# A change to a kernel

A Trainium2 kernel in raw Bass. Each change is traced through the code before it is run; then its result is given, and at the end why.

## The inputs

From the reference program:

~~~python
kernel_name = 'mk_conv_attn_hybrid_d2_conv_nhwc256_r4_6891e7'
~~~

The reference program's inputs, by name, type and shape:

~~~text
x: float32 [32, 16, 16, 64]
L0_conv_w_q: float32 [1, 1, 64, 256]
L0_conv_w_k: float32 [1, 1, 64, 256]
L0_conv_w_v: float32 [1, 1, 64, 256]
L0_conv_w_local: float32 [3, 3, 256, 256]
L0_conv_b_local: float32 [256]
L0_conv_w_out: float32 [1, 1, 256, 64]
L0_conv_b_out: float32 [64]
L1_attn_gamma: float32 [64]
L1_attn_beta: float32 [64]
L1_attn_Wq: float32 [64, 256]
L1_attn_Wk: float32 [64, 256]
L1_attn_Wv: float32 [64, 256]
L1_attn_Wg: float32 [64, 256]
L1_attn_bg: float32 [256]
L1_attn_Wo: float32 [256, 64]
L1_attn_bo: float32 [64]
L1_ffn_router_w: float32 [8, 64]
L1_ffn_w1: float32 [8, 682, 64]
L1_ffn_w2: float32 [8, 64, 682]
L1_ffn_w3: float32 [8, 682, 64]
~~~

## The kernel

This version passes the check below. Parts that the changes do not touch are left out, as marked.

~~~python
from contextlib import ExitStack
import concourse.bass as bass
from concourse import mybir
F32 = mybir.dt.float32
F32R = mybir.dt.float32r
ALU = mybir.AluOpType
ACT = mybir.ActivationFunctionType
AX = mybir.AxisListType
P = 128
BATCH, SIDE, C = 32, 16, 64
L = SIDE * SIDE
TOK = BATCH * L
# ... lines 13 to 19 left out
class Steps:
    def __init__(self, engine, sem, per=0):
        self.engine, self.sem, self.per = engine, sem, per
        self.base, self.n = 0, 0
    def round(self, i):
        assert self.per == 0 or self.n in (0, self.per), (self.n, self.per)
        self.base, self.n = i * self.per, 0
# ... lines 27 to 29 left out
    def settle(self):
        self.engine.wait_ge(self.sem, self.base + self.n)
    def then(self, ins):
        self.did(ins)
        self.settle()
class Shared:
    pass
def allocate(nc, ctx):
    def sb(name, shape, dt=F32):
        return ctx.enter_context(nc.sbuf_tensor(name, shape, dt))
    s = Shared()
    s.ident = sb("ident", [P, P])
    s.x1 = sb("residual", [P, TILES, C])
    s.mean_of_group = sb("mean_of_group", [P, P])
    s.fold = sb("fold", [P, C])
    return s
def constants(nc, s, sem):
    done, filled = sem("constants_done"), sem("constants_filled")
    with nc.Block() as block:
        @block.gpsimd
        def _(eng):
            eng.memset(s.ident[:, :], 0.0).then_inc(filled, 1)
            eng.wait_ge(filled, 1)
            eng.affine_select(out=s.ident[:, :], in_=s.ident[:, :], compare_op=ALU.not_equal, fill=1.0,
                              base=0, pattern=[[-1, P]], channel_multiplier=1).then_inc(done, 1)
            eng.memset(s.mean_of_group[:, :], 1.0 / (2 * L)).then_inc(done, 1)
            eng.memset(s.fold[:, :], 0.0).then_inc(filled, 1)
            for half in range(2):
                eng.wait_ge(filled, 2 + half)
                eng.affine_select(out=s.fold[:, :], in_=s.fold[:, :], compare_op=ALU.not_equal, fill=1.0,
                                  base=-half * C, pattern=[[-1, C]], channel_multiplier=1).then_inc(filled, 1)
            eng.wait_ge(filled, 4)
            eng.wait_ge(done, 2)
def conv_weights(nc, ctx, s, a, sem):
    def sb(name, shape, dt=F32):
        return ctx.enter_context(nc.sbuf_tensor(name, shape, dt))
    s.score_w = sb("score_w", [P, 2, 2, C])
    s.value_w = sb("value_w", [P, 2, 2, 2, C])
    s.tap_w = sb("tap_w", [P, TAPS, 2, C], F32R)
    s.conv_bias = sb("conv_bias", [P, 1])
    with ExitStack() as own:
        def tmp(name, shape, dt=F32):
            return own.enter_context(nc.sbuf_tensor(name, shape, dt))
# ... lines 73 to 88 left out
        with nc.Block() as block:
# ... lines 90 to 157 left out
            def _(eng):
# ... lines 159 to 164 left out
                eng.tensor_tensor(s.conv_bias[0:C, :], psB[0:C, 1, 256:257], b_out[:, :], ALU.add).then_inc(dve_did, 1)
# ... lines 166 to 169 left out
def group_norm(nc, s, sem):
    with ExitStack() as own:
        def tmp(name, shape, dt=F32):
            return own.enter_context(nc.sbuf_tensor(name, shape, dt))
# ... lines 174 to 187 left out
        def spread(t):
            return t[:, :, :].unsqueeze(3).to_broadcast([P, BATCH, groups, 2])
        with nc.Block() as block:
            @block.tensor
            def _(eng):
                eng.wait_ge(x_in, 16 * 2 * WIN)
                for k, t in enumerate((x, sq)):
                    for q in range(PARTS):
                        if k == 1:
                            eng.wait_ge(squares, 1)
                        for h in range(2):
                            first = 2 * q * per + h
                            last = eng.matmul(ps[:, k, q, :], s.mean_of_group[:, :], t[:, first:2 * (q + 1) * per:2, :],
# ... lines 201 to 209 left out
            def _(eng):
                mine = Steps(eng, dve_did)
                for q in range(PARTS):
                    eng.wait_ge(sums, q + 1)
                    mine.did(eng.tensor_reduce(mean[:, q * per:(q + 1) * per, :],
                                               ps[:, 0, q, :].rearrange("p (b g e) -> p b g e", g=groups, e=2), AX.X, ALU.add))
# ... lines 216 to 219 left out
                for q in range(PARTS):
                    eng.wait_ge(sums, PARTS + q + 1)
                    mine.did(eng.tensor_reduce(var[:, q * per:(q + 1) * per, :],
                                               ps[:, 1, q, :].rearrange("p (b g e) -> p b g e", g=groups, e=2), AX.X, ALU.add))
                mine.settle()
                eng.tensor_scalar(var[:, :, :], var[:, :, :], 1e-5, None, ALU.add).then_inc(var_ready, 1)
# ... lines 226 to 228 left out
                for h in range(2):
                    eng.tensor_tensor(half(s.xn, h), half(x, h), spread(rstd), ALU.mult).then_inc(normed, 1)
def newton(eng, mine, y, v, t):
    mine.then(eng.tensor_tensor(t, y, y, ALU.mult))
    mine.then(eng.tensor_tensor(t, t, v, ALU.mult))
    mine.then(eng.tensor_scalar(t, t, -0.5, 1.5, ALU.mult, ALU.add))
    mine.then(eng.tensor_tensor(y, y, t, ALU.mult))
def conv_attention(nc, s, a, sem):
    with ExitStack() as own:
        def tmp(name, shape, dt=F32):
            return own.enter_context(nc.sbuf_tensor(name, shape, dt))
# ... lines 240 to 273 left out
        def there(n):
            return sym(n) or 0 <= n < BATCH
        def rows(half):
            return slice(half * C, (half + 1) * C)
        with nc.Block() as block:
            @block.sync
            def _(eng):
# ... lines 281 to 283 left out
                def stage(n, par):
                    wait(eng, turned_n, n - 1)
                    eng.dma_start(staged[par][:, :, :], s.xn[:, bass.ds(2 * n, 2), :]).then_inc(staged_n[par], 16)
# ... lines 287 to 293 left out
            def _(eng):
# ... lines 295 to 302 left out
                def padded(n, par):
                    eng.wait_ge(xw_n, n + 1)
                    wait(eng, conv_n, n - 1)
                    for t in range(2):
                        eng.tensor_tensor(interior(par, t), squares(par, t),
                                          one[:, 0:1].unsqueeze(2).unsqueeze(3).to_broadcast([P, WIN, 2, WIN]), ALU.mult).then_inc(hi_n, 1)
# ... lines 309 to 312 left out
                def normalize(n, e):
# ... lines 314 to 316 left out
                    eng.tensor_tensor(probs[e][:, :, :], shifted[e][:, :, :],
                                      rden[e][:, :].unsqueeze(2).to_broadcast([P, HEADS, WTOK]), ALU.mult).then_inc(prob_n, 1)
# ... lines 319 to 410 left out
            def _(eng):
# ... lines 412 to 431 left out
                def evict(n):
                    eng.wait_ge(o_n, n + 1)
                    eng.activation(s.conv[:, bass.ds(n * L, L)], ps_c[:, 0:L], ACT.Identity, bias=s.conv_bias[:, 0:1]).then_inc(evict_n, 1)
# ... lines 435 to 454 left out
            def _(eng):
# ... lines 456 to 465 left out
                def maximum(n, e):
                    eng.wait_ge(s_n, n + 1)
                    eng.tensor_reduce(mx[e][:, :], scores(e), AX.X, ALU.max).then_inc(max_n, 1)
                def shift(n, e):
                    eng.wait_ge(max_n, 2 * n + e + 1)
                    wait(eng, prob_n, 2 * n + e - 1)
                    eng.tensor_tensor(shifted[e][:, :, :], scores(e),
                                      mx[e][:, :].unsqueeze(2).to_broadcast([P, HEADS, WTOK]), ALU.subtract).then_inc(sub_n, 1)
                def sums(n, e):
                    eng.wait_ge(exp_n, 2 * n + e + 1)
                    eng.tensor_reduce(den[e][:, :], shifted[e][:, :, :], AX.X, ALU.add).then_inc(den_n, 1)
# ... lines 477 to 495 left out
def axial_weights(nc, s, a, sem):
    with ExitStack() as own:
        def tmp(name, shape, dt=F32):
            return own.enter_context(nc.sbuf_tensor(name, shape, dt))
        raw = tmp("proj_raw", [P, 4, HC])
        loads, kept, scaled, split_n = sem("proj_loads"), sem("kept_loads"), sem("proj_scaled"), sem("proj_split")
        with nc.Block() as block:
# ... lines 503 to 520 left out
            def _(eng):
                eng.wait_ge(loads, 16 * 8)
                eng.tensor_scalar(raw[:, 0, :], raw[:, 0, :], D ** -0.5 * L ** -0.5, None, ALU.mult).then_inc(scaled, 1)
# ... lines 524 to 532 left out
def sym(n):
    return not isinstance(n, int)
def wait(eng, semaphore, n):
    if sym(n) or n > 0:
        eng.wait_ge(semaphore, n)
# ... lines 538 to 543 left out
def ln_center(eng, mine, b, center_n):
    mine.then(eng.tensor_reduce(b.sum[:, :], b.x[:, :, :], AX.X, ALU.add))
    mine.then(eng.tensor_scalar(b.sum[:, :], b.sum[:, :], 1.0 / C, None, ALU.mult))
    eng.tensor_tensor(b.xc[:, :, :], b.x[:, :, :], b.sum[:, :].unsqueeze(2).to_broadcast([P, PAIR, C]), ALU.subtract).then_inc(center_n, 1)
def ln_variance(eng, mine, b, sq_n, sq_wait, var_n):
    eng.wait_ge(sq_n, sq_wait)
    mine.then(eng.tensor_reduce(b.var[:, :], b.sq[:, :, :], AX.X, ALU.add))
    eps = 1e-5
    eng.tensor_scalar(b.var[:, :], b.var[:, :], (1 + eps) / C, eps * eps, ALU.mult, ALU.add).then_inc(var_n, 1)
def ln_scale(eng, mine, b, roots_n, root_wait, center_n):
# ... lines 554 to 557 left out
    mine.then(eng.tensor_tensor(b.xc[:, :, :], b.xc[:, :, :], b.rstd[:, :].unsqueeze(2).to_broadcast([P, PAIR, C]), ALU.mult))
# ... lines 559 to 566 left out
def axial_scores(nc, s, sem):
    with ExitStack() as own:
        def tmp(name, shape, dt=F32):
            return own.enter_context(nc.sbuf_tensor(name, shape, dt))
# ... lines 571 to 598 left out
        with nc.Block() as block:
            @block.gpsimd
            def _(eng):
# ... lines 602 to 605 left out
                def keep(m):
                    eng.wait_ge(res_n, m + 1)
                    eng.tensor_copy(s.x1[:, bass.ds(m * PAIR, PAIR), :], b.x[:, :, :]).then_inc(kept_n, 1)
                def body(m, par, half, norms, projects):
                    if norms:
                        wait(eng, f_n, m - 1)
                        eng.tensor_copy(staged[par][:, :, :], by_position[:, bass.ds(4 * PAIR * m, 4 * PAIR), :]).then_inc(staged_n, 1)
                    if projects:
                        keep(m - 1)
# ... lines 615 to 631 left out
            def _(eng):
# ... lines 633 to 648 left out
                def project(g):
# ... lines 650 to 652 left out
                    for m in range(4):
                        for k in range(2):
                            last = eng.matmul(ps_qk[m][:, :], s.proj[k][:, m // 2, (m % 2) * P:(m % 2 + 1) * P],
                                              s.xt[:, bass.ds(g * GTOK, GTOK)], start=(k == 0), stop=(k == 1))
# ... lines 657 to 665 left out
                def body(m, par, half, norms, projects):
# ... lines 667 to 671 left out
                    if sym(m) or m >= 3:
# ... lines 673 to 684 left out
            def _(eng):
# ... lines 686 to 691 left out
                def body(m, par, half, norms, projects):
                    if projects:
                        for j in range(2):
                            eng.wait_ge(x_n, 2 * m - 1 + j)
                            eng.activation(s.xt[:, bass.ds((2 * m - 2 + j) * GTOK, GTOK)], ps_x[j][:, :], ACT.Copy).then_inc(xt_n, 1)
# ... lines 697 to 714 left out
            def _(eng):
# ... lines 716 to 721 left out
                def body(m, par, half, norms, projects):
# ... lines 723 to 725 left out
                    if norms:
# ... lines 727 to 729 left out
                        eng.tensor_tensor(b.x[:, :, :], s.x1[:, bass.ds(m * PAIR, PAIR), :],
                                          ps_f[:, :].rearrange("p (t c) -> p t c", t=PAIR), ALU.add).then_inc(res_n, 1)
# ... lines 732 to 742 left out
                    if norms:
                        mine.then(eng.tensor_tensor(b.xc[:, :, :], b.xc[:, :, :], s.gamma[:, :].unsqueeze(1).to_broadcast(wide), ALU.mult))
                        eng.tensor_tensor(b.xc[:, :, :], b.xc[:, :, :], s.beta[:, :].unsqueeze(1).to_broadcast(wide), ALU.add).then_inc(z_n, 1)
# ... lines 746 to 757 left out
                mine.then(eng.tensor_reduce(top[:, :], att[:, :, :], AX.X, ALU.max))
                eng.tensor_tensor(att[:, :, :], att[:, :, :], top[:, :].unsqueeze(2).to_broadcast([P, 2, BATCH]), ALU.subtract).then_inc(top_n, 1)
                eng.wait_ge(exp_n, 1)
                mine.then(eng.tensor_reduce(den[:, :], att[:, :, :], AX.X, ALU.add))
                mine.then(eng.reciprocal(top[:, :], den[:, :]))
                mine.then(eng.tensor_tensor(att[:, :, :], att[:, :, :], top[:, :].unsqueeze(2).to_broadcast([P, 2, BATCH]), ALU.mult))
# ... lines 764 to 769 left out
def axial_values(nc, s, sem):
    with ExitStack() as own:
        def tmp(name, shape, dt=F32):
            return own.enter_context(nc.sbuf_tensor(name, shape, dt))
# ... lines 774 to 792 left out
        with nc.Block() as block:
            @block.gpsimd
            def _(eng):
                def body(g, par):
                    wait(eng, g_n, 2 * (g - par))
                    eng.tensor_copy(xs[par][:, :], s.xt[:, bass.ds(g * GTOK, GTOK)].bitcast(F32)).then_inc(xs_n, 1)
                by_groups(eng, body)
            @block.tensor
            def _(eng):
# ... lines 802 to 840 left out
                def body(m, par, this, before):
                    if this:
                        values(m, par)
                    if before:
# ... lines 845 to 848 left out
                    if before:
# ... lines 850 to 852 left out
            def _(eng):
                def body(g, par, this, before):
# ... lines 855 to 867 left out
            def _(eng):
                def body(g, par, this, before):
# ... lines 870 to 875 left out
                    if before:
                        for m in range(2):
                            eng.wait_ge(t_n, 2 * g + m - 1)
                            eng.wait_ge(g_c, 2 * g + m - 1)
                            eng.tensor_tensor(og[1 - par][:, m, :], ps_t[m][:, :], gate[1 - par][:, m, :], ALU.mult).then_inc(og_n, 1)
                        eng.wait_ge(r_n, g)
                        wait(eng, res_n, g - 1)
                        eng.tensor_tensor(biased[:, :, :], ps_r[:, 0:GROUP * C].rearrange("p (t c) -> p t c", c=C),
                                          s.bo[:, :].unsqueeze(1).to_broadcast([P, GROUP, C]), ALU.add).then_inc(biased_n, 1)
                        eng.wait_ge(biased_n, g)
                        tiles = s.x1[:, bass.ds((g - 1) * GROUP, GROUP), :]
                        eng.tensor_tensor(tiles, tiles, biased[:, :, :], ALU.add).then_inc(res_n, 1)
                rounds(eng, body)
EXPERTS, HID = 8, 682
HCHUNK, HCHUNKS = 114, 6
HPAD = HCHUNK * HCHUNKS
PAIRS_OF_CHUNKS = HCHUNKS // 2
SLOT = 512
FTILES = 2 * TOK // SLOT + EXPERTS - 1
SLOTS = FTILES * SLOT
EXPERT_ROWS = TOK // SLOT
R = SLOT // P
ROW = C + 2
def expert_weights(nc, s, a, sem):
    with ExitStack() as own:
        def tmp(name, shape, dt=F32):
            return own.enter_context(nc.sbuf_tensor(name, shape, dt))
        w13 = [tmp(f"w13_in{i}", [HCHUNK, HCHUNKS, 2, C]) for i in range(2)]
# ... lines 904 to 909 left out
        HALF = HCHUNKS // 2
        with nc.Block() as block:
            @block.gpsimd
            def _(eng):
                for i in range(2):
                    eng.memset(w13[i][:, HCHUNKS - 1], 0.0).then_inc(zeroed, 1)
                    eng.memset(w2[i][:, HID:HPAD], 0.0).then_inc(zeroed, 1)
                for t in range(TILES):
                    for k in range(2):
                        eng.indirect_dma_start(s.slot_x[:, :], bass.IndirectOffsetOnAxis(s.slot[k][:, t:t + 1], 0),
# ... lines 920 to 922 left out
            def _(eng):
                eng.wait_ge(zeroed, 4)
                whole = (HCHUNKS - 1) * HCHUNK
                for e in range(EXPERTS):
# ... lines 927 to 929 left out
                    for m, name in enumerate(("w1", "w3")):
                        w = a[f"L1_ffn_{name}"][e]
                        eng.dma_start(w13[i][:, 0:HCHUNKS - 1, m, :], w[0:whole, :].rearrange("(k p) c -> p k c", p=HCHUNK)).then_inc(in_n[i], 16)
                        eng.dma_start(w13[i][0:HID - whole, HCHUNKS - 1, m, :], w[whole:HID, :]).then_inc(in_n[i], 16)
                    eng.dma_start(w2[i][:, 0:HID], a["L1_ffn_w2"][e]).then_inc(in_n[i], 16)
            @block.tensor
            def _(eng):
                for e in range(EXPERTS):
# ... lines 938 to 948 left out
                    for k in range(HCHUNKS):
# ... lines 950 to 952 left out
            def _(eng):
                for e in range(EXPERTS):
# ... lines 955 to 958 left out
                    eng.activation(s.w2[:, e, :, :], ps_2[i][0:HCHUNK, 0:HCHUNKS * C].rearrange("p (k c) -> p k c", c=C),
                                   ACT.Copy).then_inc(w2_n, 1)
            @block.vector
            def _(eng):
                for e in range(EXPERTS):
                    eng.wait_ge(turned, 3 * e + 2)
                    eng.tensor_copy(s.w13[:, e, HALF * HCHUNK:HPAD], ps[1][e % 2][:, 0:HALF * HCHUNK]).then_inc(second_n, 1)
def route(nc, s, a, sem):
    with ExitStack() as own:
        def tmp(name, shape, dt=F32):
            return own.enter_context(nc.sbuf_tensor(name, shape, dt))
        mean, var, rstd, root = (tmp(f"rt_{n}", [P, TILES]) for n in ("mean", "var", "rstd", "root_of_var"))
        sq = [tmp(f"rt_sq{i}", [P, QTILES, C]) for i in range(2)]
        hl = [tmp(f"rt_hl{i}", [P, QTILES, P]) for i in range(2)]
        xt = [tmp(f"rt_xt{i}", [P, GTOK]) for i in range(2)]
        probs, work = tmp("rt_probs", [P, TILES, EXPERTS]), tmp("rt_work", [P, TILES, EXPERTS])
        pick = [tmp(f"rt_pick{k}", [P, TILES, EXPERTS]) for k in range(2)]
        number = tmp("rt_number", [P, EXPERTS])
        best = [tmp(f"rt_best{k}", [P, TILES]) for k in range(2)]
        small = tmp("rt_small", [P, TILES])
        before, ones = tmp("rt_before", [P, P]), tmp("rt_ones", [P, P])
        total, ahead = tmp("rt_total", [P, EXPERTS, TILES]), tmp("rt_ahead", [P, EXPERTS, TILES])
        one_row = tmp("rt_one_row", [P, TILES])
        step = tmp("rt_step", [P, EXPERT_ROWS])
        over = tmp("rt_over", [P, EXPERTS, EXPERT_ROWS])
        count, end, start = tmp("rt_count", [P, EXPERTS]), tmp("rt_end", [P, EXPERTS]), tmp("rt_start", [P, EXPERTS])
        slot_f = tmp("rt_slot_f", [P, TILES])
# ... lines 986 to 991 stand in the diff
        center_n, sq_n, var_n, root_n, z_n, hi_n, lo_n, x_n, xt_n, l_n, twin_n = (
            sem(f"rt_{n}") for n in ("center", "sq", "var", "root", "z", "hi", "lo", "x", "xt", "logit", "second_rows"))
        const_n, max_n, exp_n, picked_n, ranked_n, slots_n, zero_n = (
            sem(f"rt_{n}") for n in ("const", "max", "exp", "picked", "ranked", "slots", "zero_slots"))
        rw_n = sem("rt_router_loads")
        filled_n, ids_n = sem("rt_filled"), sem("rt_ids")
        blank = tmp("rt_blank", [P, R, ROW])
        def quarter(q):
            return slice(q * QTILES, (q + 1) * QTILES)
        with nc.Block() as block:
            @block.sync
            def _(eng):
                for half in range(2):
                    eng.dma_start(s.router[half * C:(half + 1) * C, :], a["L1_ffn_router_w"].rearrange("e c -> c e"),
                                  allow_slow_non_contiguous=True).then_inc(rw_n, 16)
                eng.wait_ge(filled_n, 2)
                eng.dma_start(s.slot_x[:, :].rearrange("(k p r) c -> p k (r c)", p=P, r=R),
                              blank[:, :, :].rearrange("p r c -> p (r c)").unsqueeze(1).to_broadcast([P, FTILES, R * ROW])).then_inc(zero_n, 16)
# ... lines 1010 to 1012 left out
                eng.dma_start(s.summed[TOK:TOK + SLOT, :].rearrange("(p r) c -> p r c", p=P), blank[:, :, 0:C]).then_inc(zero_n, 16)
                eng.wait_ge(zero_n, 16 * 6)
            @block.gpsimd
            def _(eng):
                eng.memset(blank[:, :, :], 0.0).then_inc(filled_n, 1)
                eng.wait_ge(filled_n, 1)
                for q in range(4):
                    wait(eng, ids_n, q)
                    eng.iota(s.rows[0][q * BATCH:(q + 1) * BATCH, :, C + 1].bitcast(mybir.dt.int32), pattern=[[4, TILES]], base=q,
                             channel_multiplier=L).then_inc(ids_n, 1)
                eng.wait_ge(ids_n, 4)
                eng.tensor_copy(s.rows[1][:, :, C + 1].bitcast(mybir.dt.int32), s.rows[0][:, :, C + 1].bitcast(mybir.dt.int32)).then_inc(ids_n, 1)
                eng.wait_ge(filled_n, 1)
                eng.iota(blank[:, :, C + 1].bitcast(mybir.dt.int32), pattern=[[1, R]], base=TOK, channel_multiplier=R).then_inc(filled_n, 1)
                eng.memset(ones[:, :], 1.0).then_inc(const_n, 1)
                eng.memset(one_row[:, :], 1.0).then_inc(const_n, 1)
                eng.wait_ge(const_n, 2)
                eng.affine_select(out=before[:, :], in_=ones[:, :], compare_op=ALU.is_gt, fill=0.0, base=0,
                                  pattern=[[1, P]], channel_multiplier=-1).then_inc(const_n, 1)
                for t, n, by in ((number, EXPERTS, 1), (step, EXPERT_ROWS, SLOT), (tile_no, FTILES, 1)):
                    eng.iota(t[:, :], pattern=[[by, n]], base=0, channel_multiplier=0,
                             allow_small_or_imprecise_dtypes=True).then_inc(const_n, 1)
                eng.wait_ge(ids_n, 5)
            @block.tensor
            def _(eng):
                eng.wait_ge(rw_n, 32)
                def logits(g):
                    eng.wait_ge(xt_n, g + 1)
                    for t in range(GROUP):
                        tile = g * GROUP + t
                        last = eng.matmul(ps_l[:, tile * EXPERTS:(tile + 1) * EXPERTS], xt[g % 2][:, t * P:(t + 1) * P], s.router[:, :],
                                          start=True, stop=True)
                    last.then_inc(l_n, 1)
                for g in range(GROUPS):
                    q, place = divmod(g, QTILES // GROUP)
                    if place == 0:
                        eng.wait_ge(hi_n, q + 1)
                        eng.wait_ge(lo_n, q + 1)
                    wait(eng, xt_n, g - 1)
                    for t in range(GROUP):
                        last = eng.transpose(ps_x[g % 2][:, t * P:(t + 1) * P], hl[q % 2][:, place * GROUP + t, :], s.ident[:, :])
                    last.then_inc(x_n, 1)
# ... lines 1055 to 1060 left out
                eng.matmul(ps_p[:, :], before[:, :], chosen, start=True, stop=True)
                eng.matmul(ps_c[:, :], ones[:, :], chosen, start=True, stop=True).then_inc(ranked_n, 1)
            @block.scalar
            def _(eng):
                def square(q):
                    wait(eng, var_n, q - 1)
                    eng.wait_ge(center_n, q + 1)
                    eng.activation(sq[q % 2][:, :, :], s.rows[0][:, quarter(q), 0:C], ACT.Square).then_inc(sq_n, 1)
# ... lines 1069 to 1075 left out
                for q in range(QUARTERS):
# ... lines 1077 to 1079 left out
                    eng.activation(root[:, quarter(q)], var[:, quarter(q)], ACT.Sqrt).then_inc(root_n, 1)
# ... lines 1081 to 1086 left out
                    eng.activation(hl[q % 2][:, :, 0:C].bitcast(F32R), s.rows[0][:, quarter(q), 0:C], ACT.Copy).then_inc(hi_n, 1)
                    eng.activation(s.rows[1][:, quarter(q), 0:C], s.rows[0][:, quarter(q), 0:C], ACT.Copy).then_inc(twin_n, 1)
# ... lines 1089 to 1097 left out
            def _(eng):
                mine = Steps(eng, sem("rt_norm_dve"))
                def over_channels(t, q):
                    return t[:, quarter(q)].unsqueeze(2).to_broadcast([P, QTILES, C])
                def center(q):
                    x, m = s.x1[:, quarter(q), :], mean[:, quarter(q)]
                    mine.then(eng.tensor_reduce(m, x, AX.X, ALU.add))
                    mine.then(eng.tensor_scalar(m, m, 1.0 / C, None, ALU.mult))
                    eng.tensor_tensor(s.rows[0][:, quarter(q), 0:C], x, over_channels(mean, q), ALU.subtract).then_inc(center_n, 1)
                center(0)
                center(1)
                for q in range(QUARTERS):
                    v, r, t = var[:, quarter(q)], rstd[:, quarter(q)], root[:, quarter(q)]
                    eng.wait_ge(sq_n, q + 1)
                    mine.then(eng.tensor_reduce(v, sq[q % 2][:, :, :], AX.X, ALU.add))
                    eng.tensor_scalar(v, v, 1.0 / C, 1e-5, ALU.mult, ALU.add).then_inc(var_n, 1)
# ... lines 1114 to 1118 left out
                    eng.tensor_tensor(s.rows[0][:, quarter(q), 0:C], s.rows[0][:, quarter(q), 0:C], over_channels(rstd, q),
                                      ALU.mult).then_inc(z_n, 1)
                    eng.wait_ge(hi_n, q + 1)
                    eng.tensor_tensor(hl[q % 2][:, :, C:2 * C], s.rows[0][:, quarter(q), 0:C], hl[q % 2][:, :, 0:C],
                                      ALU.subtract).then_inc(lo_n, 1)
                logits = ps_l[:, :].rearrange("p (t e) -> p t e", e=EXPERTS)
                wide = [P, TILES, EXPERTS]
                mine = Steps(eng, sem("rt_pick_dve"))
                def over_experts(t):
                    return t[:, :].unsqueeze(2).to_broadcast(wide)
                def over_tokens(t):
                    return t[:, :].unsqueeze(1).to_broadcast(wide)
                eng.wait_ge(l_n, GROUPS)
                eng.wait_ge(const_n, 6)
                mine.then(eng.tensor_reduce(small[:, :], logits, AX.X, ALU.max))
                eng.tensor_tensor(work[:, :, :], logits, over_experts(small), ALU.subtract).then_inc(max_n, 1)
                eng.wait_ge(exp_n, 1)
                mine.then(eng.tensor_reduce(small[:, :], work[:, :, :], AX.X, ALU.add))
                mine.then(eng.reciprocal(small[:, :], small[:, :]))
                mine.then(eng.tensor_tensor(probs[:, :, :], work[:, :, :], over_experts(small), ALU.mult))
                for k in range(2):
                    mine.then(eng.tensor_reduce(best[k][:, :], probs[:, :, :], AX.X, ALU.max))
                    mine.then(eng.tensor_tensor(work[:, :, :], probs[:, :, :], over_experts(best[k]), ALU.is_lt))
                    mine.then(eng.tensor_scalar(work[:, :, :], work[:, :, :], float(EXPERTS), None, ALU.mult))
                    mine.then(eng.tensor_tensor(work[:, :, :], work[:, :, :], over_tokens(number), ALU.add))
                    mine.then(eng.tensor_reduce(small[:, :], work[:, :, :], AX.X, ALU.min))
                    mine.then(eng.tensor_tensor(pick[k][:, :, :], over_tokens(number), over_experts(small), ALU.is_equal))
                    if k == 0:
                        mine.then(eng.tensor_scalar(work[:, :, :], pick[0][:, :, :], 2.0, None, ALU.mult))
                        mine.then(eng.tensor_tensor(probs[:, :, :], probs[:, :, :], work[:, :, :], ALU.subtract))
                eng.tensor_tensor(work[:, :, :], pick[0][:, :, :], pick[1][:, :, :], ALU.add).then_inc(picked_n, 1)
                mine.then(eng.tensor_tensor(small[:, :], best[0][:, :], best[1][:, :], ALU.add))
                mine.then(eng.tensor_scalar(small[:, :], small[:, :], 1e-9, None, ALU.add))
                mine.then(eng.reciprocal(small[:, :], small[:, :]))
                for k in range(2):
                    mine.did(eng.tensor_tensor(s.rows[k][:, :, C], best[k][:, :], small[:, :], ALU.mult))
                eng.wait_ge(ranked_n, 1)
                mine.then(eng.tensor_copy(total[:, :, :], ps_c[:, :].rearrange("p (t e) -> p e t", e=EXPERTS)))
                for e in range(EXPERTS):
                    mine.did(eng.tensor_tensor_scan(ahead[:, e, :], one_row[:, :], total[:, e, :], 0.0, ALU.mult, ALU.add))
                mine.settle()
                mine.then(eng.tensor_tensor(over[:, :, :], ahead[:, :, TILES - 1:TILES].to_broadcast([P, EXPERTS, EXPERT_ROWS]),
                                            step[:, :].unsqueeze(1).to_broadcast([P, EXPERTS, EXPERT_ROWS]), ALU.is_gt))
                mine.then(eng.tensor_reduce(count[:, :], over[:, :, :], AX.X, ALU.add))
                mine.then(eng.tensor_tensor_scan(end[:, :], one_row[:, 0:EXPERTS], count[:, :], 0.0, ALU.mult, ALU.add))
                mine.then(eng.tensor_tensor(start[:, :], end[:, :], count[:, :], ALU.subtract))
                mine.then(eng.tensor_scalar(start[:, :], start[:, :], float(SLOT), None, ALU.mult))
                mine.then(eng.tensor_tensor(ahead[:, :, :], ahead[:, :, :], total[:, :, :], ALU.subtract))
                mine.then(eng.tensor_tensor(ahead[:, :, :], ahead[:, :, :], start[:, :].unsqueeze(2).to_broadcast([P, EXPERTS, TILES]), ALU.add))
                mine.then(eng.tensor_tensor(probs[:, :, :], ps_p[:, :].rearrange("p (t e) -> p t e", e=EXPERTS),
                                            ahead[:, :, :].rearrange("p e t -> p t e"), ALU.add))
                for k in range(2):
                    mine.then(eng.tensor_tensor(work[:, :, :], probs[:, :, :], pick[k][:, :, :], ALU.mult))
                    mine.then(eng.tensor_reduce(slot_f[:, :], work[:, :, :], AX.X, ALU.add))
                    eng.tensor_copy(s.slot[k][:, :], slot_f[:, :]).then_inc(slots_n, 1)
                    eng.wait_ge(slots_n, k + 1)
                mine.then(eng.tensor_tensor(past[:, :, :], tile_no[:, :].unsqueeze(2).to_broadcast([P, FTILES, EXPERTS]),
                                            end[:, :].unsqueeze(1).to_broadcast([P, FTILES, EXPERTS]), ALU.is_ge))
# ... lines 1177 to 1182 stand in the diff
            return own.enter_context(nc.sbuf_tensor(name, shape, dt))
        I32, U32 = mybir.dt.int32, mybir.dt.uint32
        x = [tmp(f"ex_x{i}", [P, R, C + ROW]) for i in range(4)]
        gate = [tmp(f"ex_gate{i}", [P, R]) for i in range(4)]
        number = [tmp(f"ex_number{i}", [P, R], I32) for i in range(4)]
        xt = [tmp(f"ex_xt{i}", [P, SLOT]) for i in range(2)]
        w13 = [tmp(f"ex_w13_{i}", [P, HPAD]) for i in range(2)]
        w2 = [tmp(f"ex_w2_{i}", [HCHUNK, HCHUNKS, C]) for i in range(2)]
        act = [tmp(f"ex_act{i}", [HCHUNK, SLOT]) for i in range(2)]
        h = [tmp(f"ex_h{i}", [HCHUNK, HCHUNKS, SLOT]) for i in range(2)]
        y = tmp("ex_y", [P, SLOT])
        paced = tmp("ex_paced_by", [P, 2])
        out = [tmp(f"ex_out{i}", [P, R, C]) for i in range(2)]
        def bank(name):
            return own.enter_context(nc.psum_tensor(name, [P, 512], F32))
        ps_x, ps_o = bank("ex_ps_x"), bank("ex_ps_o")
        ps_y, ps_1, ps_3 = ([bank(f"ex_ps_{n}{i}") for i in range(2)] for n in "y13")
        x_in = [sem(f"ex_x_in{i}") for i in range(4)]
        gate_n, x_n, xt_n, w13_n, w2_n, h1_n, h3_n, act_n, h_n, y_n, yc_n, o_n, oc_n = (
            sem(f"ex_{n}") for n in ("gate", "x", "xt", "w13", "w2", "h1", "h3", "act", "h", "y", "y_copied", "o", "o_copied"))
        added, paced_n = sem("ex_added"), sem("ex_paced")
        slot_x = s.slot_x[:, :].rearrange("(k p r) c -> k p r c", p=P, r=R)
        LAST = FTILES - 1
        ROUNDS = (FTILES - 4 - 1) // 4
        def run(eng, body, rounds=ROUNDS):
            for k in range(4):
                body(k, k, 0)
            with eng.Fori(1, rounds + 1) as i:
                for u in range(4):
                    body(4 * i + u, u, i)
            for k in range(4 + 4 * rounds, FTILES):
                body(k, k % 4, k // 4)
        def after(k, n):
            return sym(k) or k >= n
        def before_last(k):
            return sym(k) or k < LAST
        def half(i):
            return slice(i * C, (i + 1) * C)
        with nc.Block() as block:
            @block.sync
            def _(eng):
                def load(k, buf):
                    rows = slot_x[bass.ds(k, 1)].rearrange("o p r c -> (o p) r c")
                    eng.dma_start(x[buf][:, :, C:C + ROW], rows).then_inc(x_in[buf], 16)
                    eng.dma_start(x[buf][:, :, 0:C], rows[:, :, 0:C]).then_inc(x_in[buf], 16)
                def body(k, buf, quarter):
                    if sym(k) or k + 4 <= LAST:
                        eng.wait_ge(gate_n, k + 1)
                        eng.wait_ge(x_n, k + 1)
                        load(k + 4, buf)
                for k in range(4):
                    load(k, k)
                run(eng, body, ROUNDS - 1)
            @block.gpsimd
            def _(eng):
# ... lines 1238 to 1244 stand in the diff
                def scatter(k, buf):
                    for j in range(R):
                        eng.indirect_dma_start(s.summed[:, :], bass.IndirectOffsetOnAxis(number[buf][:, j:j + 1].bitcast(U32), 0),
                                               out[buf % 2][:, j, :], None, compute_op=ALU.add).then_inc(added, 16)
                def body(k, buf, quarter):
                    if after(k, 2):
                        wait_result(k - 2)
                        scatter(k - 2, (buf - 2) % 4)
                run(eng, body)
                for k in (LAST - 1, LAST):
                    wait_result(k)
                    scatter(k, k % 4)
                eng.wait_ge(added, 16 * R * FTILES)
            @block.tensor
            def _(eng):
                def turn_in(k, buf, quarter):
                    eng.wait_ge(x_in[buf], 32 * (quarter + 1))
                    wait(eng, xt_n, k)
                    for r in range(R):
                        last = eng.transpose(ps_x[:, r * P:(r + 1) * P], x[buf][:, r, 0:2 * C], s.ident[:, :])
                    last.then_inc(x_n, 1)
                def hidden(k, par, c):
                    if c == 0:
                        eng.wait_ge(xt_n, k + 1)
                        eng.wait_ge(w13_n, k + 1)
                    wait(eng, act_n, HCHUNKS * k + c - 1)
                    wait(eng, h_n, HCHUNKS * k + c - 1)
                    for i, (ps, done) in enumerate(((ps_1, h1_n), (ps_3, h3_n))):
                        eng.matmul(ps[c % 2][0:HCHUNK, :], w13[par][half(i), c * HCHUNK:(c + 1) * HCHUNK], xt[par][half(i), :],
                                   start=True, stop=True).then_inc(done, 1)
                def product(k, par):
                    eng.wait_ge(w2_n, k + 1)
                    wait(eng, yc_n, k - 1)
                    for pair in range(PAIRS_OF_CHUNKS):
                        eng.wait_ge(h_n, HCHUNKS * k + 2 * pair + 2)
# ... lines 1280 to 1284 left out
                def turn_out(k):
                    eng.wait_ge(yc_n, k + 1)
                    wait(eng, oc_n, k)
                    for r in range(R):
                        last = eng.matmul(ps_o[:, r * C:(r + 1) * C], y[:, r * P:(r + 1) * P], s.fold[:, :], start=True, stop=True)
                    last.then_inc(o_n, 1)
                def body(k, buf, quarter):
                    par = buf % 2
                    for c in range(HCHUNKS):
                        hidden(k, par, c)
                        if c == 1 and after(k, 1):
                            product(k - 1, 1 - par)
                        if c == 2:
                            if after(k, 2):
                                turn_out(k - 2)
                            if before_last(k):
                                turn_in(k + 1, (buf + 1) % 4, quarter + (buf + 1) // 4)
                turn_in(0, 0, 0)
                run(eng, body)
                turn_out(LAST - 1)
                product(LAST, LAST % 2)
                turn_out(LAST)
            @block.scalar
            def _(eng):
# ... lines 1309 to 1311 left out
                def weights(k, par):
                    e = eng.value_load(s.owner[0:1, bass.ds(k, 1)], min_val=0, max_val=EXPERTS - 1)
                    eng.activation(w2[par][:, :, :], s.w2[:, bass.ds(e, 1)].rearrange("p o k c -> p (o k) c"),
# ... lines 1315 to 1319 left out
                def body(k, buf, quarter):
                    par = buf % 2
                    for c in range(HCHUNKS):
                        eng.wait_ge(h1_n, HCHUNKS * k + c + 1)
                        wait(eng, h_n, HCHUNKS * k + c - 1)
                        eng.activation(act[c % 2][:, :], ps_1[c % 2][0:HCHUNK, :], ACT.Silu).then_inc(act_n, 1)
                        if c == 1:
                            weights(k, par)
                        if c == 2:
                            if after(k, 1):
                                copy_y(k - 1, 1 - par)
                            if before_last(k):
                                across(k + 1, 1 - par)
                across(0, 0)
                run(eng, body)
                copy_y(LAST, LAST % 2)
            @block.vector
            def _(eng):
                def weights(k, par):
                    e = eng.value_load(s.owner[0:1, bass.ds(k, 1)], min_val=0, max_val=EXPERTS - 1)
                    eng.tensor_scalar(w13[par][:, :], s.w13[:, bass.ds(e, 1), :].rearrange("p o n -> p (o n)"),
                                      1.0, None, ALU.mult).then_inc(w13_n, 1)
                def keep(k, buf, quarter):
                    wait(eng, added, 16 * R * (k - 3))
                    eng.wait_ge(x_in[buf], 32 * (quarter + 1))
                    eng.tensor_copy(gate[buf][:, :], x[buf][:, :, 2 * C])
                    eng.tensor_copy(number[buf][:, :], x[buf][:, :, 2 * C + 1].bitcast(I32)).then_inc(gate_n, 1)
                def result(k, buf):
                    eng.wait_ge(o_n, k + 1)
                    wait(eng, added, 16 * R * (k - 1))
                    eng.tensor_tensor(out[buf % 2][:, :, :], ps_o[:, 0:R * C].rearrange("p (r c) -> p r c", c=C),
                                      gate[buf][:, :].unsqueeze(2).to_broadcast([P, R, C]), ALU.mult).then_inc(oc_n, 1)
                def body(k, buf, quarter):
                    par = buf % 2
                    for c in range(HCHUNKS):
                        eng.wait_ge(act_n, HCHUNKS * k + c + 1)
                        eng.wait_ge(h3_n, HCHUNKS * k + c + 1)
                        if c == 0:
                            wait(eng, y_n, k - 1)
# ... lines 1359 to 1370 stand in the diff
def finish(nc, s, out, sem):
    copied = sem("output_copied")
    with nc.Block() as block:
        @block.sync
        def _(eng):
            eng.dma_start(out.rearrange("b r c e -> (b r c) e"), s.summed[0:TOK, :]).then_inc(copied, 16)
            eng.wait_ge(copied, 16)
def hybrid_block(nc, a, out):
    with ExitStack() as ctx:
        def sem(name):
            return ctx.enter_context(nc.semaphore(name))
        s = allocate(nc, ctx)
        constants(nc, s, sem)
        with ExitStack() as upto_layer2:
            def sb(name, shape, dt=F32):
                return upto_layer2.enter_context(nc.sbuf_tensor(name, shape, dt))
            s.conv = sb("conv_out", [P, TOK])
            with ExitStack() as layer1:
                s.xn = layer1.enter_context(nc.sbuf_tensor("gn_xn", [P, TILES, C], F32))
                s.gn_x, s.gn_x_in = layer1.enter_context(nc.sbuf_tensor("gn_x", [P, TILES, C], F32)), sem("gn_x_in")
                s.x1_in = sem("residual_in")
                conv_weights(nc, layer1, s, a, sem)
                group_norm(nc, s, sem)
                conv_attention(nc, s, a, sem)
            s.xt = sb("norm_T", [P, TOK], F32R)
            s.proj = [sb(f"proj{k}", [P, 4, HC], F32R) for k in range(2)]
            s.wo, s.bo, s.bg = sb("wo_sb", [P, 2, C]), sb("bo_sb", [P, C]), sb("bg_sb", [P, 2])
            s.gamma, s.beta = sb("gamma_sb", [P, C]), sb("beta_sb", [P, C])
            s.att_w = sb("att_w", [P, HEADS, P])
            axial_weights(nc, s, a, sem)
            axial_scores(nc, s, sem)
            axial_values(nc, s, sem)
        def sb(name, shape, dt=F32):
# ... lines 1404 to 1409 stand in the diff
        s.slot_x = nc.dram_tensor("slot_x", [SLOTS, ROW], F32, kind="Internal").ap()
        s.summed = nc.dram_tensor("summed", [TOK + SLOT, C], F32, kind="Internal").ap()
        with ExitStack() as dispatch:
            s.rows = [dispatch.enter_context(nc.sbuf_tensor(f"rows{k}", [P, TILES, ROW], F32)) for k in range(2)]
            route(nc, s, a, sem)
            expert_weights(nc, s, a, sem)
        experts(nc, s, sem)
        finish(nc, s, out, sem)
_INS = ['x', 'L0_conv_w_q', 'L0_conv_w_k', 'L0_conv_w_v', 'L0_conv_w_local', 'L0_conv_b_local', 'L0_conv_w_out',
        'L0_conv_b_out', 'L1_attn_gamma', 'L1_attn_beta', 'L1_attn_Wq', 'L1_attn_Wk', 'L1_attn_Wv', 'L1_attn_Wg',
        'L1_attn_bg', 'L1_attn_Wo', 'L1_attn_bo', 'L1_ffn_router_w', 'L1_ffn_w1', 'L1_ffn_w2', 'L1_ffn_w3']
_OUTS = [((BATCH, SIDE, SIDE, C), 'float32')]
def kernel(**inputs):
    import numpy as _np
    import concourse.bacc as _bacc
    from concourse import mybir as _mybir
# ... lines 1426 to 1437 left out
~~~

## The check

Each version is built for the chip and then run in the instruction-level simulator with its race detector on. The run must end, and the outputs must be finite and agree with the reference within bounds. A version can fail by a data race, a semaphore race, a deadlock, NaN or inf, wrong values, a read of memory that it has not written, or a refusal by the build. The simulator fills memory that was never written with NaN and refuses most reads of bytes that still belong to an earlier tile.

## Change 1, to the kernel above

~~~diff
--- before.py
+++ after.py
@@ -986,6 +986,7 @@
         tile_no = tmp("rt_tile_no", [P, FTILES])
         past = tmp("rt_past", [P, FTILES, EXPERTS])
         owner = tmp("rt_owner", [P, FTILES])
+        others = tmp("rt_others", [P, FTILES])
         def bank(name):
             return own.enter_context(nc.psum_tensor(name, [P, 512], F32))
         ps_x, ps_l, ps_p, ps_c = [bank(f"rt_ps_x{i}") for i in range(2)], bank("rt_ps_l"), bank("rt_ps_p"), bank("rt_ps_c")
@@ -1177,6 +1178,10 @@
                 mine.then(eng.tensor_reduce(owner[:, :], past[:, :, :], AX.X, ALU.add))
                 mine.then(eng.tensor_scalar(owner[:, :], owner[:, :], float(EXPERTS - 1), None, ALU.min))
                 mine.then(eng.tensor_copy(s.owner[:, :], owner[:, :]))
+                mine.then(eng.tensor_tensor(past[:, :, :], past[:, :, :], count[:, :].unsqueeze(1).to_broadcast([P, FTILES, EXPERTS]), ALU.mult))
+                mine.then(eng.tensor_reduce(others[:, :], past[:, :, :], AX.X, ALU.add))
+                mine.then(eng.tensor_scalar(others[:, :], others[:, :], 16.0 * R, 1.0, ALU.mult, ALU.max))
+                mine.then(eng.tensor_copy(s.others[:, :], others[:, :]))
 def experts(nc, s, sem):
     with ExitStack() as own:
         def tmp(name, shape, dt=F32):
@@ -1238,7 +1243,9 @@
                 eng.memset(paced[:, :], 1.0).then_inc(paced_n, 1)
                 eng.wait_ge(paced_n, 1)
                 def wait_result(k):
-                    wait(eng, added, 16 * R * k)
+                    if sym(k) or k > 0:
+                        earlier = eng.value_load(s.others[0:1, bass.ds(k, 1)], min_val=1, max_val=16 * R * FTILES)
+                        eng.wait_ge(added, earlier)
                     eng.wait_ge(paced_n, k + 1)
                     eng.wait_ge(oc_n, k + 1)
                     eng.tensor_tensor(paced[:, 1:2], paced[:, 0:1], paced[:, 0:1], ALU.mult).then_inc(paced_n, 1)
@@ -1359,12 +1366,11 @@
                         eng.tensor_tensor(h[par][:, c, :], act[c % 2][:, :], ps_3[c % 2][0:HCHUNK, :], ALU.mult).then_inc(h_n, 1)
                         if c == 1 and before_last(k):
                             weights(k + 1, 1 - par)
-                        if c == 2 and before_last(k):
-                            keep(k + 1, (buf + 1) % 4, quarter + (buf + 1) // 4)
+                        if c == HCHUNKS - 1:
+                            keep(k, buf, quarter)
                         if c == 3 and after(k, 2):
                             result(k - 2, (buf - 2) % 4)
                 weights(0, 0)
-                keep(0, 0, 0)
                 run(eng, body)
                 result(LAST - 1, (LAST - 1) % 4)
                 result(LAST, LAST % 4)
@@ -1404,6 +1410,7 @@
             return ctx.enter_context(nc.sbuf_tensor(name, shape, dt))
         s.slot = [sb(f"slot{k}", [P, TILES], mybir.dt.uint32) for k in range(2)]
         s.owner = sb("owner", [P, FTILES], mybir.dt.int32)
+        s.others = sb("adds_of_other_experts", [P, FTILES], mybir.dt.int32)
         s.router = sb("router", [P, EXPERTS])
         s.w13 = sb("w13", [P, EXPERTS, HPAD])
         s.w2 = sb("w2_sb", [HCHUNK, EXPERTS, HCHUNKS, C])
~~~

### Trace

1. The diff, hunk by hunk.
- Route: a new SBUF tile `others`, `[P, FTILES]` fp32.
- Route, vector engine: four instructions that overwrite `past`, reduce it into `others`, scale and clamp that, and cast it into `s.others`.
- `wait_result(k)` on gpsimd: the constant wait on `added` at `16 * R * k` becomes a wait on a register loaded from `s.others[0:1, k]`.
- Vector body of `experts`: `keep(k + 1, ...)` at `c == 2` becomes `keep(k, ...)` at `c == HCHUNKS - 1`, and `keep(0, 0, 0)` is removed.
- `hybrid_block`: `s.others`, int32 `[P, FTILES]`, is allocated next to `s.owner`.

2. Constants. SLOT = 512, R = 4, TOK = 8192, FTILES = 2*8192/512 + 7 = 39, LAST = 38. One scatter is R = 4 indirect DMAs with `.then_inc(added, 16)`, so 64 per tile. ROUNDS = 34 // 4 = 8: tiles 0 to 3, a loop over 4 to 35, then 36 to 38. The two new tiles cost 2 * 39 * 4 = 312 bytes per partition, which is small.

3. Is `s.others` written before it is read, and with what? `past[k, e]` is 1 where k >= `end[e]`, so `others[k]` becomes the sum of `count[e]` over finished experts. It is then multiplied by 16.0 * 4 = 64 and raised to at least 1. `count` is already settled by `mine.then`. The multiply on `past` follows the settled `tensor_reduce(owner, past)`. Each of the four is a `mine.then`, so each waits for the one before it. The values are whole numbers of at most 64 * 39 = 2496, exact in fp32 and inside `max_val`. The read is in a later Block, after the last `settle`. This place closes.

4. Are the new operands legal? The multiply takes two SBUF inputs starting at partition 0, and `tensor_scalar` has two immediates. `value_load` of an int32 cell is the form already used for `s.owner`. How `wait_ge` takes a loaded value is not among the printed lines, so nothing rests on it.

5. Does the moved `keep` lose an order? `keep(k)` writes `gate[k%4]` and `number[k%4]` after `wait(eng, added, 16 * R * (k - 3))`, which is meant to cover the scatters of tiles 0 to k-4. Its consumers are `result(k)`, run in body k+2, and `scatter(k)`, after `oc_n` k+1. At the tail, body 38 ends with `keep(38)`, then `result(37)` increments `oc_n` to 38. `turn_out(38)` has `wait(eng, oc_n, k)` = 38 before it raises `o_n` to 39, for which `result(38)` waits. The gate copy therefore has a semaphore chain through a later vector instruction before it is read.

6. Can the moved `keep` stall everything? `load(k + 4)` waits for `gate_n` k+1, now met at the end of body k. Tile k+4 is needed by `turn_in(k + 4)` inside body k+3, so the load still precedes its use. `keep(k)` needs scatter k-4, whose result was issued in body k-2. For k = 4: `added` >= 64, from scatter(0), whose result ran in body 2. No cycle.

7. The new wait, first trips. Suppose expert 0 owns at least two tiles; 16384 picks over 8 experts average 2048, or four tiles. Then `others[1]` = max(0, 1) = 1. `wait_result(0)` skips the wait, and scatter(0) issues four DMAs, each adding 16 to `added`. `wait_result(1)` waits for `added` >= 1. Any one of those four DMAs can meet that. The earlier code waited for 64, which only all four together give. The Trainium skill's DMA page says that only the full 16 of a DMA means its data has landed, and an intermediate value does not tell which bytes have.

8. Does the loose wait matter by itself? For rows of `s.summed`, tiles of one expert hold different tokens, so their destinations differ. The gpsimd side seems to need no more there. The question passes to the other users of `added`.

9. `result(k)` has `wait(eng, added, 16 * R * (k - 1))`, protecting `out[k % 2]`, which scatter(k-2) reads. Take k = 2: the wait is 64, meant as "scatter(0) has finished". Previously scatter(1) was not issued until `added` reached 64, so only scatter(0) could supply those 64.

Now `wait_result(1)` needs `added` >= 1, `paced_n` >= 2 and `oc_n` >= 2. `result(1)` itself has `wait(eng, added, 0)`, which emits nothing, so `oc_n` = 2 does not depend on scatter(0). Scatter(0) and scatter(1) can be in flight together: eight DMAs, all adding to `added`. The value 64 can be made of 48 from scatter(0) and 16 from scatter(1). `result(2)` then overwrites `out[0]` while one DMA of scatter(0) may still read it.

10. Does one queue order these completions? The same DMA page states that two in-flight DMAs sharing a semaphore can satisfy a wait before the earlier has landed, and asks for one semaphore per in-flight slot. It also says nothing orders DMAs across the 16 engines. So the order is not given.

11. Middle trip, with expert 0 holding tiles 0 to 3: tile 4 gives `others[4]` = 256, a full count of tiles 0 to 3, which is sound. For tile 5 it stays 256 if expert 1 owns it, so scatter(5) may overlap scatter(4), and `result(6)` at 320 is ambiguous in the same way. `keep(k)` at 64*(k-3) is weaker but behind an older scatter.

12. Tail. Tiles past `end[7]` have every expert finished, so each waits for the same total. Blank tiles carry the same numbers TOK + p*R + r, from the `iota` into `blank`. Two such tiles in flight accumulate into the same rows of `s.summed`: an unordered access to DRAM, if the draw leaves at least two spare tiles. The addends come from zero gates, so values hardly change, but it is a possible data race, late in the run.

13. Weighing. The arithmetic of `others`, the moved `keep` and the absence of a cycle all hold. The fault met first is on `added`: the wait for 1 at tile 1, then the wait for 64 in `result(2)`, can be met by increments of different DMAs, once expert 0 owns two tiles. The reuse of `out` and the blank-row collision follow from the same loss of order. The forecast is a semaphore race; a data race on `out` or `s.summed` is second. A pass would need the detector to treat same-queue DMA completions as ordered.

Verdict before the run: it fails with a semaphore race (chance of passing: 17 in 100).

### Result

The version failed with a semaphore race.

~~~text
SemaphoreRace: Pool (I-4313) waits for semaphore $235 ex_added >= 1, which can be met by Pool (I-4292) (incremented it to 16) and also by Pool (I-4301) (incremented it to 64): on hardware the wait may pass after either.
~~~

## Trying a fix

Step 7 found it: Pool's I-4313 is the `ex_added` >= 1 of `wait_result(1)`, which I-4292 (16) or I-4301 (64) of `scatter(0)` can meet. The repair gives each `out` buffer its own count, waited for in multiples of 64, and makes spare tiles wait (step 12).

~~~diff
--- before.py
+++ after.py
@@ -1179,7 +1179,13 @@
                 mine.then(eng.tensor_scalar(owner[:, :], owner[:, :], float(EXPERTS - 1), None, ALU.min))
                 mine.then(eng.tensor_copy(s.owner[:, :], owner[:, :]))
+                mine.then(eng.tensor_scalar(count[:, EXPERTS - 1:EXPERTS], count[:, EXPERTS - 1:EXPERTS], float(FTILES), None, ALU.add))
                 mine.then(eng.tensor_tensor(past[:, :, :], past[:, :, :], count[:, :].unsqueeze(1).to_broadcast([P, FTILES, EXPERTS]), ALU.mult))
                 mine.then(eng.tensor_reduce(others[:, :], past[:, :, :], AX.X, ALU.add))
-                mine.then(eng.tensor_scalar(others[:, :], others[:, :], 16.0 * R, 1.0, ALU.mult, ALU.max))
+                mine.then(eng.tensor_tensor(others[:, :], others[:, :], tile_no[:, :], ALU.is_ge))
+                mine.then(eng.tensor_scalar(tile_no[:, :], tile_no[:, :], 0.5, None, ALU.mult))
+                mine.then(eng.tensor_tensor(others[:, :], others[:, :], tile_no[:, :], ALU.add))
+                for first in (1, 2):
+                    mine.then(eng.tensor_scalar(others[:, first:FTILES:2], others[:, first:FTILES:2], -0.5 * first, None, ALU.add))
+                mine.then(eng.tensor_scalar(others[:, :], others[:, :], 16.0 * R, 16.0 * R, ALU.mult, ALU.max))
                 mine.then(eng.tensor_copy(s.others[:, :], others[:, :]))
 def experts(nc, s, sem):
@@ -1206,5 +1212,5 @@
         gate_n, x_n, xt_n, w13_n, w2_n, h1_n, h3_n, act_n, h_n, y_n, yc_n, o_n, oc_n = (
             sem(f"ex_{n}") for n in ("gate", "x", "xt", "w13", "w2", "h1", "h3", "act", "h", "y", "y_copied", "o", "o_copied"))
-        added, paced_n = sem("ex_added"), sem("ex_paced")
+        added, paced_n = [sem(f"ex_added{i}") for i in range(2)], sem("ex_paced")
         slot_x = s.slot_x[:, :].rearrange("(k p r) c -> k p r c", p=P, r=R)
         LAST = FTILES - 1
@@ -1243,8 +1249,8 @@
                 eng.memset(paced[:, :], 1.0).then_inc(paced_n, 1)
                 eng.wait_ge(paced_n, 1)
-                def wait_result(k):
+                def wait_result(k, buf):
                     if sym(k) or k > 0:
                         earlier = eng.value_load(s.others[0:1, bass.ds(k, 1)], min_val=1, max_val=16 * R * FTILES)
-                        eng.wait_ge(added, earlier)
+                        eng.wait_ge(added[(buf + 1) % 2], earlier)
                     eng.wait_ge(paced_n, k + 1)
                     eng.wait_ge(oc_n, k + 1)
@@ -1253,14 +1259,15 @@
                     for j in range(R):
                         eng.indirect_dma_start(s.summed[:, :], bass.IndirectOffsetOnAxis(number[buf][:, j:j + 1].bitcast(U32), 0),
-                                               out[buf % 2][:, j, :], None, compute_op=ALU.add).then_inc(added, 16)
+                                               out[buf % 2][:, j, :], None, compute_op=ALU.add).then_inc(added[buf % 2], 16)
                 def body(k, buf, quarter):
                     if after(k, 2):
-                        wait_result(k - 2)
+                        wait_result(k - 2, (buf - 2) % 4)
                         scatter(k - 2, (buf - 2) % 4)
                 run(eng, body)
                 for k in (LAST - 1, LAST):
-                    wait_result(k)
+                    wait_result(k, k % 4)
                     scatter(k, k % 4)
-                eng.wait_ge(added, 16 * R * FTILES)
+                for i in range(2):
+                    eng.wait_ge(added[i], 16 * R * ((FTILES + 1 - i) // 2))
             @block.tensor
             def _(eng):
@@ -1348,5 +1355,5 @@
                                       1.0, None, ALU.mult).then_inc(w13_n, 1)
                 def keep(k, buf, quarter):
-                    wait(eng, added, 16 * R * (k - 3))
+                    wait(eng, added[buf % 2], 8 * R * (k - 2 - buf % 2))
                     eng.wait_ge(x_in[buf], 32 * (quarter + 1))
                     eng.tensor_copy(gate[buf][:, :], x[buf][:, :, 2 * C])
@@ -1354,5 +1361,5 @@
                 def result(k, buf):
                     eng.wait_ge(o_n, k + 1)
-                    wait(eng, added, 16 * R * (k - 1))
+                    wait(eng, added[buf % 2], 8 * R * (k - buf % 2))
                     eng.tensor_tensor(out[buf % 2][:, :, :], ps_o[:, 0:R * C].rearrange("p (r c) -> p r c", c=C),
                                       gate[buf][:, :].unsqueeze(2).to_broadcast([P, R, C]), ALU.mult).then_inc(oc_n, 1)
~~~

`result(k)` waits for `scatter(k - 2)`, so each count holds one unfinished scatter, and every wait names a multiple of 64. The table asks for `scatter(k - 1)` at an expert's first tile, a spare tile and tiles 1 and 2. Risks are one more semaphore, the strided table updates, and overlapping indirect adds that the detector may judge by whole tensor; the four unordered adds of one tile already pass. Chance of passing: 77 in 100.

The patched version passed the check.

The run confirms that counts split by buffer parity and loaded targets in whole multiples of 64 pass the check; the patched version was not run on a chip. It cures the fault, and scatters of one expert may still overlap. It gives up that overlap at tiles 1 and 2, where the target is 64 at least. The spare-tile wait also mends step 12's collision, though no run tested that hunk alone.

## Why change 1 failed

A wait for at least a count on a DMA semaphore is sound only if every increment it does not count is ordered after the wait or after the increments it counts. The DMAs of one scatter are ordered neither way for a wait for 1. The starting kernel waited for `16 * R * k` before `scatter(k)`, a total that all earlier DMAs had to supply. That wait by itself guards no data while both tiles belong to one expert (step 8). By the Trainium skill's DMA page, where two DMAs in flight on one semaphore can meet a wait before the earlier has landed, a chip is exposed in `result(2)`, which overwrites `out[0]`; this was not run on a chip.

The trace in hindsight. Step 7 decided it, and steps 9 and 10 gave the rule that shaped the repair. The result settles the doubt left in step 13: the checker did not take the completions of one scatter's DMAs as ordered.

The mixed 64 of step 9, the later tiles of step 11 and the spare tiles of step 12 are consistent with the code, but no run showed them, since the failing run stopped earlier. The patched version removes all three. Adding `FTILES` to the last expert's `count` brings a spare tile's sum up to its `tile_no` or above, so it waits for the tile before it. That expert 0 owned two tiles was an assumption about the draw; a wait for 1 at `wait_result(1)` bears out that the first expert with tokens did.

In the patched version step 5's moved `keep` needs no separate order for `number[buf]`: `result(k - 2)` at `c == 3` of the same body already waits for `scatter(k - 4)`. Under change 1 both waits had the same target, `16 * R * (k - 3)`, so both had the weakness of step 9.

To carry over. When a wait on a DMA semaphore is loosened so that more DMAs may be in flight, check that its value, and every other wait on that semaphore, can be met only by the full count of the intended DMAs. Otherwise raise the target, order the other DMAs after the wait or after the counted ones, or give each in-flight buffer its own semaphore. A semaphore of its own is not enough where several DMAs serve one buffer: the wait must still name their whole count, as the multiples of 64 do here.
